# A change to a kernel

A Trainium2 kernel in raw Bass for eight cores. Each change is traced through the code before it is run; then its result is given, and at the end why.

## The inputs

From the reference program:

~~~python
kernel_name = 'mk_adj_ffn_d1_adj_r2_beff75'
_drawn_inputs = setup_inputs
def setup_inputs(seed: int=0):
    np.random.seed(seed)
    _w = jnp.asarray
    def _rec_inputs():
        import jax
        import jax.numpy as jnp
        _gk = jax.random.key(seed)
        x = -0.0002928 + 1 * jax.random.normal(jax.random.fold_in(_gk, 1), (4096, 256), jnp.float32)
        _a = jax.random.bernoulli(jax.random.fold_in(_gk, 2), 0.000488281, (4096, 4096))
        _a = jnp.logical_or(_a, jnp.swapaxes(_a, -1, -2))
        _a = jnp.logical_or(_a, jnp.eye(4096, dtype=bool))
        _af = _a.astype(jnp.float32)
        _af = _af * jax.random.uniform(jax.random.fold_in(_gk, 3), (4096, 4096), jnp.float32, 0.05, 5.41998)
        adj = _af
        return (x, adj)
    x, adj = _rec_inputs()
    def _L0_gnn_setup():
        import jax, jax.numpy as jnp
        import numpy as np
        N = 4096
        D = 256
        EPS = 1e-12
        key = jax.random.key(seed)
        k1, k2 = jax.random.split(key)
        cur = jax.random.normal(k1, (N, D), dtype=jnp.float32)
        incidence_m = jax.random.normal(k2, (N, N), dtype=jnp.float32)
        return {'cur': cur, 'incidence_m': incidence_m}
    _L0_gnn_all = _L0_gnn_setup()
    _L0_gnn_in = {k: v for k, v in _L0_gnn_all.items() if k in ()}
    del _L0_gnn_all
    def _L0_ffn_setup():
        import jax, jax.numpy as jnp
        import numpy as np
        MAX_THRESHOLD = 0.25
        B, S, D, E = (8, 2048, 256, 8)
        key = jax.random.key(seed)
        ks = jax.random.split(key, 5)
        scale = 1.0 / np.sqrt(D)
        return {'inputs': jax.random.normal(ks[0], (B, S, D), dtype=jnp.float32), 'W_gate': jax.random.normal(ks[1], (D, E), dtype=jnp.float32) * scale, 'b_gate': jnp.zeros((E,), dtype=jnp.float32), 'W_thr': jax.random.normal(ks[2], (D, 1), dtype=jnp.float32) * scale, 'b_thr': jnp.zeros((1,), dtype=jnp.float32), 'W_exp': jax.random.normal(ks[3], (E, D, D), dtype=jnp.float32) * scale, 'b_exp': jnp.zeros((E, D), dtype=jnp.float32)}
    _L0_ffn_all = _L0_ffn_setup()
    _L0_ffn_in = {k: v for k, v in _L0_ffn_all.items() if k in ('W_gate', 'b_gate', 'W_thr', 'b_thr', 'W_exp', 'b_exp')}
    del _L0_ffn_all
    return {'x': x, 'adj': adj, 'L0_ffn_W_gate': _L0_ffn_in['W_gate'], 'L0_ffn_b_gate': _L0_ffn_in['b_gate'], 'L0_ffn_W_thr': _L0_ffn_in['W_thr'], 'L0_ffn_b_thr': _L0_ffn_in['b_thr'], 'L0_ffn_W_exp': _L0_ffn_in['W_exp'], 'L0_ffn_b_exp': _L0_ffn_in['b_exp']}
def setup_inputs(seed=0):
    import zlib
    import numpy as np
    out = dict(_drawn_inputs(seed))
    spreads = {'L0_ffn_b_gate': (0.0, 0.1), 'L0_ffn_b_exp': (0.0, 0.1)}
    factors = {}
    for name, (base, spread) in spreads.items():
        noise = np.random.default_rng([zlib.crc32(name.encode()), seed]).standard_normal(out[name].shape)
        drawn = base * np.exp(spread * noise) if base else spread * noise
        out[name] = jnp.asarray(drawn.astype(out[name].dtype))
    for name, factor in factors.items():
        out[name] = (out[name] * factor).astype(out[name].dtype)
    return out
~~~

## The kernel

This version passes the check below. Parts that the changes do not touch are left out, as marked.

~~~python
from contextlib import ExitStack
import numpy as np
import concourse.bass as bass
import concourse.mybir as mybir
from concourse.bass_utils import run_bass_kernel_spmd
F32 = mybir.dt.float32
F32R = mybir.dt.float32r
BF16 = mybir.dt.bfloat16
ALU = mybir.AluOpType
ACT = mybir.ActivationFunctionType
AX = mybir.AxisListType
P = 128
CORES = 8
N = 4096
D = 256
E = 8
LN_EPS = 1e-5
NORM_EPS = 1e-12
MAX_THRESHOLD = 0.25
ROWS = N // CORES
G = ROWS // P
J = N // P
DH = D // P
ONES = 2
DX = D + ONES
NG = E + 1
NGP = NG + 1
PAIR = 2
PAIRS = E // PAIR
W_QUARTERS = 4
B_LOW = 32
B_ROWS = B_LOW + PAIRS
ROW_PAIR = 2
STAT = 3
SHARED = 3
JOINED = SHARED
CHUNK = 2
CHUNKS = J // CHUNK
WIDTH = CHUNK * SHARED * P
TILE = 1024
TILE_BLOCKS = TILE // P
TILES = J // TILE_BLOCKS
SIZE = [WIDTH] * CHUNKS + [TILE] * TILES
STEPS = len(SIZE)
FIRST_UNIT = [sum(SIZE[:s]) // P for s in range(STEPS + 1)]
RING = 24
ADJ_RING = 4
X_RING = 8
def place(s):
    first = FIRST_UNIT[s] % RING * P
    assert first + SIZE[s] <= RING * P
    return slice(first, first + SIZE[s])
def steps_over(s):
    return min(n for n in range(s + 1) if FIRST_UNIT[n] >= FIRST_UNIT[s + 1] - RING)
BATCHES = (tuple(range(SHARED)), (JOINED,))
EXPERTS = [(g, q) for batch in BATCHES for q in range(PAIRS) for g in batch]
LAST = len(EXPERTS) - 1
TILE_LOAD_AT = (1, 3, 5, 7)
OTHERS_LOAD_AT = 6
OWN_LOAD_AT = 10
W_LOAD_AT = (13, 15)
SIGNS_AT = (2, 4, 6, 7)
COUNT_JOINED_AT = 7
BOUND_JOINED_AT = 9
INVERSE_JOINED_AT = 11
DIAG_AT = 10
SPREAD_AT = 9
SCALE_MASK_AT = (11, 11, 13, 14)
JOIN_AT = (12, 12, 14, 15)
GATE_HIGH_AT = 8
GATE_LOW_AT = 8
B_HIGH_AT = 9
B_LOW_AT = 12
WARM_UP = 24
TURN_AT = (24, 28)
def build_program():
    nc = bass.Bass("TRN2", target_bir_lowering=False)
    x_all = nc.dram_tensor("x_all", [P, J // ROW_PAIR, D * ROW_PAIR], F32, kind="ExternalInput").ap()
    x_own = nc.dram_tensor("x_own", [P, G, D], F32, kind="ExternalInput").ap()
    adj_shared = nc.dram_tensor("adj_shared", [P, CHUNKS, WIDTH], F32, kind="ExternalInput").ap()
    adj_joined = nc.dram_tensor("adj_joined", [P, TILES, TILE], F32, kind="ExternalInput").ap()
    w_exp = nc.dram_tensor("w_exp", [P, DH, E * D], F32, kind="ExternalInput").ap()
    b_exp = nc.dram_tensor("b_exp", [PAIRS, PAIR * D], F32, kind="ExternalInput").ap()
    gate = nc.dram_tensor("gate", [P, DH, NG], F32, kind="ExternalInput").ap()
    gate_b = nc.dram_tensor("gate_b", [1, NG], F32, kind="ExternalInput").ap()
    out = nc.dram_tensor("out", [P, G, D], F32, kind="ExternalOutput").ap()
    with ExitStack() as ctx:
        def sb(name, shape, dt=F32):
            return ctx.enter_context(nc.sbuf_tensor(name, shape, dt))
        def sem(name):
            return ctx.enter_context(nc.semaphore(name))
        x_in = sb("x_in", [P, X_RING, CHUNK * D])
        adj_in = sb("adj_in", [P, ADJ_RING, WIDTH])
        adj_tile = sb("adj_tile", [P, TILES, TILE])
        xn_hi = sb("xn_hi", [P, J, DX], F32R)
        xn_lo = sb("xn_lo", [P, J, D], F32R)
        adj_hi = sb("adj_hi", [P, RING * P], F32R)
        adj_lo = sb("adj_lo", [P, RING * P], F32R)
        mask = sb("mask", [P, RING * P], F32R)
        w_hi = sb("w_hi", [P, DH, E * D], F32R)
        w_lo = sb("w_lo", [P, DH, E * D], F32R)
        scratch = sb("scratch", [P, J * P], BF16)
        idle_in = scratch[:, 0:512]
        signs = scratch
        mask_scaled = scratch[:, :].bitcast(F32)
        work = sb("work", [P, SHARED, D])
        b_in = work[:, :, :].rearrange("p g d -> p (g d)")[:, 0:PAIR * D]
        rows = b_in.rearrange("p (q i) -> p q i", q=PAIRS)
# ... lines 109 to 117 left out
        minus_half = sb("minus_half", [P, J])
# ... lines 119 to 121 left out
        count = sb("count", [P, G])
        count_least = sb("count_least", [P, G])
        inv_norm = sb("inv_norm", [P, G])
        inv_diag = sb("inv_diag", [P, P])
        degree = sb("degree", [P, G])
        inv_degree = sb("inv_degree", [P, G])
        masked_scale = sb("masked_scale", [P, G])
# ... lines 129 to 147 left out
        bank = [ctx.enter_context(nc.psum_tensor(f"bank{k}", [P, 512], F32)) for k in range(8)]
        agg = [bank[0], bank[2], bank[4], bank[6]]
        agg_m = [bank[1], bank[3], bank[5]]
# ... lines 151 to 155 left out
        FFN_BANKS = (2, 4, 5, 0, 1, 3)
        LAST_BANK = 6
        x_landed = [sem(f"x_landed{k}") for k in range(CHUNKS)]
        adj_landed = [sem(f"adj_landed{s}") for s in range(STEPS)]
        w_landed = [sem(f"w_landed{q}") for q in range(W_QUARTERS)]
# ... lines 161 to 173 left out
        xn_lo_ready = sem("xn_lo_ready")
# ... lines 175 to 184 left out
        w_hi_ready = sem("w_hi_ready")
        w_lo_ready = sem("w_lo_ready")
# ... lines 187 to 194 left out
        bounded = sem("bounded")
        inverse_joined = sem("inverse_joined")
        inverse_ready = sem("inverse_ready")
        degree_ready = sem("degree_ready")
        inv_degree_ready = sem("inv_degree_ready")
        counted = sem("counted")
        masked_scale_ready = sem("masked_scale_ready")
# ... lines 202 to 223 left out
        CONSTS = 7
        DEV_STEPS = 4
        def blocks_of(k):
            return slice(k * CHUNK, (k + 1) * CHUNK)
        def arrived(s):
            return adj_in[:, s % ADJ_RING, :] if s < CHUNKS else adj_tile[:, s - CHUNKS, :]
        def x_landing(k):
            return x_in[:, k % X_RING, :]
        def x_chunk(k):
            return x_landing(k).rearrange("p (d t) -> p t d", t=ROW_PAIR)
        def groups_of(b):
            return slice(BATCHES[b][0], BATCHES[b][-1] + 1)
        def combined_by(n):
            return PAIR * (n + 1)
        def w_place(q):
            return x_in[:, 2 * q:2 * q + 2, :].rearrange("p k e -> p (k e)")
        def w_quarter(t, q):
            h, part = divmod(q, 2)
            return t[:, h, part * TILE:(part + 1) * TILE]
        block = ctx.enter_context(nc.Block())
        @block.sync
        def _(sp):
            def load_x(k):
                if k >= X_RING:
                    sp.wait_ge(xn_lo_ready, k - X_RING + 1)
                sp.dma_start(x_landing(k), x_all[:, k, :]).then_inc(x_landed[k], 16)
            def load_adj(k):
                if k >= ADJ_RING:
                    sp.wait_ge(adj_lo_ready, k - ADJ_RING + 1)
                    sp.wait_ge(mask_ready, k - ADJ_RING + 1)
                sp.dma_start(arrived(k), adj_shared[:, k, :]).then_inc(adj_landed[k], 16)
            def load_tile(i):
                sp.dma_start(arrived(CHUNKS + i), adj_joined[:, i, :]).then_inc(adj_landed[CHUNKS + i], 16)
            def load_w(q):
                sp.wait_ge(xn_lo_ready, CHUNKS - X_RING + 2 * q + 2)
                sp.dma_start(w_place(q), w_quarter(w_exp, q)).then_inc(w_landed[q], 16)
            load_x(0)
            for k in range(CHUNKS):
                if k + 1 < CHUNKS:
                    load_x(k + 1)
                load_adj(k)
                if k in TILE_LOAD_AT:
                    load_tile(TILE_LOAD_AT.index(k))
                if k in W_LOAD_AT:
                    load_w(W_LOAD_AT.index(k))
                if k == OTHERS_LOAD_AT:
                    sp.wait_ge(b_zeroed, 1)
                    for row in (0, B_LOW):
                        sp.dma_start(b_in[row:row + PAIRS, :], b_exp).then_inc(b_landed, 16)
                    sp.wait_ge(gate_zeroed, 1)
                    sp.dma_start(gate_raw[:, :, 0:NG], gate).then_inc(gate_landed, 16)
                    sp.dma_start(gate_bias[:, :], gate_b.to_broadcast([P, NG])).then_inc(gate_b_landed, 16)
                if k == OWN_LOAD_AT:
                    sp.dma_start(x1[:, :, :], x_own).then_inc(own_landed, 16)
            for q in range(len(W_LOAD_AT), W_QUARTERS):
                load_w(q)
            for g in range(G):
                sp.wait_ge(combined, combined_by(EXPERTS.index((g, PAIRS - 1))))
                sp.dma_start(out[:, g, :], x1[:, g, :]).then_inc(stored, 16)
            sp.wait_ge(stored, 16 * G)
        @block.gpsimd
        def _(pool):
            nc.gpsimd.memset(minus_half[:, :], -0.5).then_inc(const_step, 1)
            nc.gpsimd.memset(sign_bias[:, :], -2.0 ** -120).then_inc(const_step, 1)
            nc.gpsimd.memset(ones[:, :], 1.0).then_inc(const_step, 1)
            nc.gpsimd.memset(ones_16[:, :], 1.0).then_inc(const_step, 1)
            nc.gpsimd.memset(half_16[:, 0:ONES], 0.5).then_inc(const_step, 1)
            nc.gpsimd.memset(half_16[:, ONES:2 * ONES], N / 2 / P).then_inc(const_step, 1)
            nc.gpsimd.memset(xn_hi[:, :, D:DX].bitcast(F32), 1.0).then_inc(ones_ready, 1)
            nc.gpsimd.memset(ident[:, :], 0.0)
            nc.gpsimd.memset(gate_raw[:, :, :], 0.0).then_inc(gate_zeroed, 1)
            nc.gpsimd.memset(b_in, 0.0).then_inc(b_zeroed, 1)
            def deviations(k):
                b = blocks_of(k)
                done = DEV_STEPS * k
                pool.wait_ge(stats0_done, k + 1)
                nc.gpsimd.tensor_scalar(rstd0[:, b], stats0[:, b, 2], 1 / D, LN_EPS, ALU.mult, ALU.add).then_inc(dev0_step, 1)
                nc.gpsimd.tensor_scalar(shift0[:, b], stats0[:, b, 1], -1.0, 0.0, ALU.mult, ALU.add).then_inc(dev0_step, 1)
                pool.wait_ge(dev0_step, done + 2)
                nc.gpsimd.tensor_tensor(rstd0[:, b], rstd0[:, b], minus_half[:, b], ALU.pow).then_inc(dev0_step, 1)
                pool.wait_ge(dev0_step, done + 3)
                nc.gpsimd.tensor_tensor(shift0[:, b], shift0[:, b], rstd0[:, b], ALU.mult).then_inc(dev0_step, 1)
            def b_low():
                part = b_parts[B_LOW:B_ROWS, :]
                pool.wait_ge(b_hi_ready, 1)
                pool.wait_ge(dev0_step, DEV_STEPS * (B_LOW_AT + 1))
                nc.gpsimd.tensor_tensor(part, b_in[B_LOW:B_ROWS, :], part.bitcast(F32), ALU.subtract).then_inc(b_parts_ready, 1)
                pool.wait_ge(b_parts_ready, 1)
            def pick_rows():
                pool.wait_ge(b_parts_ready, 1)
                nc.gpsimd.memset(rows, 0.0).then_inc(rows_step, 1)
                for i, row in enumerate((0, B_LOW)):
                    pool.wait_ge(rows_step, i + 1)
                    nc.gpsimd.affine_select(out=rows, in_=rows, compare_op=ALU.not_equal, fill=1.0, base=-row,
                                            pattern=[[-1, PAIRS], [0, P]], channel_multiplier=1).then_inc(rows_step, 1)
            def inverse_norms(groups):
                return nc.gpsimd.tensor_tensor(inv_norm[:, groups], count_least[:, groups],
                                               minus_half[:, 0:groups.stop - groups.start], ALU.pow)
            def inverse_deviation(g):
                pool.wait_ge(var_ready, g + 1)
                nc.gpsimd.tensor_scalar(rstd[:, g:g + 1], mean_var[:, g, 1:2], LN_EPS, None, ALU.add).then_inc(eps_added, 1)
                pool.wait_ge(eps_added, g + 1)
                nc.gpsimd.tensor_tensor(rstd[:, g:g + 1], rstd[:, g:g + 1], minus_half[:, 0:1], ALU.pow).then_inc(rstd_ready, 1)
            for k in range(CHUNKS):
                deviations(k)
                if k == 4:
                    nc.gpsimd.affine_select(out=ident[:, :], in_=ident[:, :], compare_op=ALU.not_equal, fill=1.0, base=0,
                                            pattern=[[-1, P]], channel_multiplier=1).then_inc(const_step, 1)
                if k == INVERSE_JOINED_AT:
                    pool.wait_ge(bound_joined, 1)
                    inverse_norms(slice(JOINED, G)).then_inc(inverse_joined, 1)
                if k == B_LOW_AT:
                    b_low()
            pick_rows()
            pool.wait_ge(bounded, SHARED)
            inverse_norms(groups_of(0)).then_inc(inverse_ready, 1)
            for g in range(G):
                inverse_deviation(g)
        @block.scalar
        def _(act):
            def high(s):
                if s < CHUNKS:
                    act.wait_ge(adj_landed[s], 16)
                else:
                    act.wait_ge(joined, s - CHUNKS + 1)
                if steps_over(s):
                    act.wait_ge(step_done, steps_over(s))
                nc.scalar.activation(adj_hi[:, place(s)], arrived(s), ACT.Copy).then_inc(adj_hi_ready, 1)
            def normalise_x(k):
                act.wait_ge(dev0_step, DEV_STEPS * (k + 1))
                for t in range(CHUNK):
                    j = k * CHUNK + t
                    part = x_chunk(k)[:, t, :]
                    nc.scalar.activation(part, part, ACT.Identity, bias=shift0[:, j:j + 1], scale=rstd0[:, j:j + 1]
                                         ).then_inc(xn_ready, 1)
                act.wait_ge(xn_ready, (k + 1) * CHUNK)
                nc.scalar.activation(xn_hi[:, blocks_of(k), 0:D], x_chunk(k), ACT.Copy).then_inc(xn_hi_ready, 1)
            def signs_of(i):
                act.wait_ge(adj_landed[CHUNKS + i], 16)
                if i == 0:
                    act.wait_ge(step_done, 1)
                nc.scalar.activation(signs[:, i * TILE:(i + 1) * TILE], arrived(CHUNKS + i), ACT.Sign,
                                     bias=sign_bias[:, 0:1], scale=2.0 ** 100).then_inc(signs_ready, 1)
            def gate_high():
                act.wait_ge(gate_landed, 16)
                nc.scalar.activation(gate_hi, gate_raw[:, :, :], ACT.Copy).then_inc(gate_hi_ready, 1)
            def b_high():
                act.wait_ge(b_landed, 32)
                nc.scalar.activation(b_parts[:, :], b_in, ACT.Copy).then_inc(b_hi_ready, 1)
            def pair_rows():
                act.wait_ge(rows_step, 3)
                nc.scalar.activation(b_rows[:, :, :], rows, ACT.Copy).then_inc(b_rows_ready, 1)
            def w_high(q):
                act.wait_ge(w_landed[q], 16)
                nc.scalar.activation(w_quarter(w_hi, q), w_place(q), ACT.Copy).then_inc(w_hi_ready, 1)
            def turn_high(g):
                act.wait_ge(x2_turned, g + 1)
                nc.scalar.activation(x2_hi[:, g, :], turned[g], ACT.Copy).then_inc(x2_hi_ready, 1)
            def exponents(b):
                act.wait_ge(top_ready, b + 1)
                for g in BATCHES[b]:
                    nc.scalar.activation(expd[:, g, 0:E], logits[:, g, 0:E], ACT.Exp, bias=minus_top[:, g:g + 1],
                                         accum_out=total[:, g:g + 1])
                nc.scalar.activation(expd[:, groups_of(b), E:NG], logits[:, groups_of(b), E:NG], ACT.Tanh, scale=-0.5
                                     ).then_inc(exp_ready, 1)
            def choose(b):
                act.wait_ge(bias_ready, b + 1)
                for g in BATCHES[b]:
                    nc.scalar.activation(weight[:, g, :], expd[:, g, 0:E], ACT.Relu, bias=thr_bias[:, g:g + 1],
                                         scale=2 / MAX_THRESHOLD, accum_out=wsum[:, 0, g:g + 1]).then_inc(chosen, 1)
            act.wait_ge(const_step, 2)
            nc.scalar.activation(table_out[:, :], sign_bias[:, :], ACT.Exp)
            high(0)
            for k in range(CHUNKS):
                normalise_x(k)
                if k + 1 < CHUNKS:
                    high(k + 1)
                if k in SIGNS_AT:
                    signs_of(SIGNS_AT.index(k))
                if k == GATE_HIGH_AT:
                    gate_high()
                if k == B_HIGH_AT:
                    b_high()
            w_high(0)
            w_high(1)
            high(CHUNKS)
            pair_rows()
            w_high(2)
            high(CHUNKS + 1)
            w_high(3)
            high(CHUNKS + 2)
            high(CHUNKS + 3)
            for g in BATCHES[0]:
                turn_high(g)
            exponents(0)
            choose(0)
            turn_high(JOINED)
            exponents(1)
            choose(1)
        @block.vector
        def _(dve):
            def statistics_x(k):
                dve.wait_ge(x_landed[k], 16)
                pair = stats0[:, blocks_of(k), :].rearrange("p t i -> p (t i)")
                nc.vector.bn_stats(pair, x_landing(k)).then_inc(stats0_done, 1)
            def low_x(k):
                dve.wait_ge(xn_hi_ready, k + 1)
                nc.vector.tensor_tensor(xn_lo[:, blocks_of(k), :], x_chunk(k), xn_hi[:, blocks_of(k), 0:D].bitcast(F32),
                                        ALU.subtract).then_inc(xn_lo_ready, 1)
            def masks(k):
                dve.wait_ge(adj_landed[k], 16)
                if steps_over(k):
                    dve.wait_ge(step_done, steps_over(k))
                nc.vector.tensor_scalar(mask[:, place(k)], arrived(k), 0.0, None, ALU.is_gt).then_inc(mask_ready, 1)
            def low(s):
                dve.wait_ge(adj_hi_ready, s + 1)
                if steps_over(s):
                    dve.wait_ge(step_done, steps_over(s))
                nc.vector.tensor_tensor(adj_lo[:, place(s)], arrived(s), adj_hi[:, place(s)].bitcast(F32), ALU.subtract
                                        ).then_inc(adj_lo_ready, 1)
            def bound_joined_count():
                dve.wait_ge(sign_sum_ready, 1)
                nc.vector.tensor_scalar(count_least[:, JOINED:G], sign_sum[:, 0:1], NORM_EPS ** 2, None, ALU.max
                                        ).then_inc(bound_joined, 1)
            def diagonal():
                dve.wait_ge(const_step, CONSTS)
                dve.wait_ge(inverse_joined, 1)
                nc.vector.tensor_scalar(inv_diag[:, :], ident[:, :], inv_norm[:, JOINED:G], None, ALU.mult
                                        ).then_inc(diag_ready, 1)
            def blocks(t):
                return t.rearrange("p (b r) -> p b r", r=P)
            def scaled(i):
                return mask_scaled[:, i % 2 * TILE:(i % 2 + 1) * TILE]
            def scale_mask(i):
                dve.wait_ge(spread_ready, 1)
                if i >= 2:
                    dve.wait_ge(joined, i - 1)
                along = inv_spread.unsqueeze(1).to_broadcast([P, TILE_BLOCKS, P])
                nc.vector.scalar_tensor_tensor(blocks(scaled(i)), blocks(arrived(CHUNKS + i)), 0.0, along, ALU.is_gt, ALU.mult
                                               ).then_inc(mask_scaled_ready, 1)
            def join(i):
                dve.wait_ge(mask_scaled_ready, i + 1)
                nc.vector.tensor_tensor(arrived(CHUNKS + i), arrived(CHUNKS + i), scaled(i), ALU.add).then_inc(joined, 1)
            def w_low(q):
                dve.wait_ge(w_hi_ready, q + 1)
                nc.vector.tensor_tensor(w_quarter(w_lo, q), w_place(q), w_quarter(w_hi, q).bitcast(F32), ALU.subtract
                                        ).then_inc(w_lo_ready, 1)
            def gate_low():
                dve.wait_ge(gate_hi_ready, 1)
                nc.vector.tensor_tensor(gate_lo, gate_raw[:, :, :], gate_hi.bitcast(F32), ALU.subtract
                                        ).then_inc(gate_lo_ready, 1)
            def bound_counts():
                dve.wait_ge(step_done, CHUNKS)
                for g in BATCHES[0]:
                    nc.vector.tensor_scalar(count_least[:, g:g + 1], agg_m[g][:, D:D + 1], NORM_EPS ** 2, None, ALU.max
                                            ).then_inc(bounded, 1)
            def counts():
                for g in BATCHES[0]:
                    nc.vector.tensor_copy(count[:, g:g + 1], agg_m[g][:, D:D + 1]).then_inc(counted, 1)
            def degrees():
                dve.wait_ge(counted, SHARED)
                dve.wait_ge(inverse_ready, 1)
                for g in BATCHES[0]:
                    nc.vector.scalar_tensor_tensor(degree[:, g:g + 1], count[:, g:g + 1], inv_norm[:, g:g + 1],
                                                   agg[g][:, D:D + 1], ALU.mult, ALU.add).then_inc(degree_ready, 1)
            def inverse_degrees():
                dve.wait_ge(degree_ready, SHARED)
                groups = groups_of(0)
                nc.vector.reciprocal(inv_degree[:, groups], degree[:, groups]).then_inc(inv_degree_ready, 1)
                dve.wait_ge(inv_degree_ready, 1)
                nc.vector.tensor_tensor(masked_scale[:, groups], inv_degree[:, groups], inv_norm[:, groups], ALU.mult
                                        ).then_inc(masked_scale_ready, 1)
            def inverse_degree_joined():
                dve.wait_ge(step_done, STEPS)
                nc.vector.reciprocal(inv_degree[:, JOINED:G], agg[JOINED][:, D:D + 1]).then_inc(inv_degree_ready, 1)
            def add_first(g):
                if g == 0:
                    dve.wait_ge(own_landed, 16)
                nc.vector.scalar_tensor_tensor(x1[:, g, :], agg[g][:, 0:D], inv_degree[:, g:g + 1], x1[:, g, :],
                                               ALU.mult, ALU.add).then_inc(added_first, 1)
            def add_masked(g):
                dve.wait_ge(masked_scale_ready, 1)
                dve.wait_ge(added_first, g + 1)
                nc.vector.scalar_tensor_tensor(x1[:, g, :], agg_m[g][:, 0:D], masked_scale[:, g:g + 1], x1[:, g, :],
                                               ALU.mult, ALU.add).then_inc(added, 1)
            def add_joined():
                dve.wait_ge(inv_degree_ready, 2)
                nc.vector.scalar_tensor_tensor(x1[:, JOINED, :], agg[JOINED][:, 0:D], inv_degree[:, JOINED:G],
                                               x1[:, JOINED, :], ALU.mult, ALU.add).then_inc(added, 1)
            def statistics(g):
                dve.wait_ge(added, g + 1)
                nc.vector.bn_stats(stats[:, g, :], x1[:, g, :]).then_inc(stats_ready, 1)
            def variance(g):
                dve.wait_ge(stats_ready, g + 1)
                nc.vector.bn_aggr(mean_var[:, g, :], stats[:, g, :]).then_inc(var_ready, 1)
            def normalise(g):
                dve.wait_ge(rstd_ready, g + 1)
                if g == 0:
                    dve.wait_ge(b_rows_ready, 1)
                if g == JOINED:
                    dve.wait_ge(x2_turned, 1)
                nc.vector.tensor_scalar(work[:, g % SHARED, :], x1[:, g, :], mean_var[:, g, 0:1], rstd[:, g:g + 1],
                                        ALU.subtract, ALU.mult).then_inc(xn2_ready, 1)
            def turn_low(g):
                dve.wait_ge(x2_hi_ready, g + 1)
                nc.vector.tensor_tensor(x2_lo[:, g, :], turned[g], x2_hi[:, g, :].bitcast(F32), ALU.subtract
                                        ).then_inc(x2_lo_ready, 1)
            def top(b):
                groups, n = groups_of(b), len(BATCHES[b])
                if b == 0:
                    dve.wait_ge(gate_b_landed, 16)
# ... lines 535 to 545 left out
            def thresholds(b):
                groups = groups_of(b)
                dve.wait_ge(exp_ready, b + 1)
                nc.vector.scalar_tensor_tensor(thr_bias[:, groups], expd[:, groups, E], 1.0, total[:, groups],
                                               ALU.subtract, ALU.mult).then_inc(bias_ready, 1)
            def weights(b):
                groups = groups_of(b)
                dve.wait_ge(chosen, groups.stop)
                nc.vector.scalar_tensor_tensor(wsum[:, 1, groups], wsum[:, 0, groups], 0.0, wsum[:, 0, groups],
                                               ALU.is_equal, ALU.add).then_inc(guarded, 1)
                dve.wait_ge(guarded, b + 1)
                nc.vector.reciprocal(wsum[:, 2, groups], wsum[:, 1, groups]).then_inc(inv_wsum_ready, 1)
                dve.wait_ge(inv_wsum_ready, b + 1)
                for g in BATCHES[b]:
                    nc.vector.tensor_scalar(weight_n[:, g, :], weight[:, g, :], wsum[:, 2, g:g + 1], None, ALU.mult
                                            ).then_inc(weights_ready, 1)
            def combine(n):
                g, q = EXPERTS[n]
                dve.wait_ge(weights_ready, g + 1)
                for i in range(PAIR):
                    e = q * PAIR + i
                    products = bank[FFN_BANKS[n % len(FFN_BANKS)]][:, i * D:(i + 1) * D]
                    if n == LAST:
                        products = bank[LAST_BANK if i else FFN_BANKS[n % len(FFN_BANKS)]][:, 0:D]
                        dve.wait_ge(experts_ready, n + i + 1)
                    elif i == 0:
# ... lines 572 to 574 left out
                    elif (g, q - 1) in EXPERTS:
                        dve.wait_ge(combined, combined_by(EXPERTS.index((g, q - 1))))
                    nc.vector.scalar_tensor_tensor(x1[:, g, :], products, weight_n[:, g, e:e + 1], x1[:, g, :],
                                                   ALU.mult, ALU.add).then_inc(combined, 1)
            nc.vector.memset(idle_in, 0.0).then_inc(idle_zeroed, 1)
            statistics_x(0)
            statistics_x(1)
            for k in range(CHUNKS):
                masks(k)
                low(k)
                if k + 2 < CHUNKS:
                    statistics_x(k + 2)
                low_x(k)
                if k == BOUND_JOINED_AT:
                    bound_joined_count()
                if k == DIAG_AT:
                    diagonal()
                for i in range(TILES):
                    if k == SCALE_MASK_AT[i]:
                        scale_mask(i)
                for i in range(TILES):
                    if k == JOIN_AT[i]:
                        join(i)
                if k == GATE_LOW_AT:
                    gate_low()
            w_low(0)
            w_low(1)
            low(CHUNKS)
            w_low(2)
            low(CHUNKS + 1)
            bound_counts()
            counts()
            w_low(3)
            low(CHUNKS + 2)
            degrees()
            inverse_degrees()
            add_first(0)
            add_first(1)
            add_masked(0)
            add_first(2)
            statistics(0)
            add_masked(1)
            variance(0)
            low(CHUNKS + 3)
            statistics(1)
            add_masked(2)
            variance(1)
            statistics(2)
            normalise(0)
            variance(2)
            normalise(1)
            turn_low(0)
            normalise(2)
            turn_low(1)
            turn_low(2)
            inverse_degree_joined()
            add_joined()
            statistics(JOINED)
            variance(JOINED)
            top(0)
            normalise(JOINED)
            thresholds(0)
            weights(0)
            combine(0)
            turn_low(JOINED)
            for n in range(1, 4):
                combine(n)
# ... lines 642 to 645 left out
            weights(1)
            for n in range(6, len(EXPERTS)):
                combine(n)
        @block.tensor
        def _(pe):
            def multiply_tile(s, j, at, g):
                a_hi, a_lo, m = (t[:, place(s).start + at:place(s).start + at + P] for t in (adj_hi, adj_lo, mask))
                x_hi, x_lo = xn_hi[:, j, :], xn_lo[:, j, :]
                start, stop = j == 0, j == J - 1
                nc.tensor.matmul(agg[g][:, 0:DX], a_hi, x_hi, start=start, stop=False)
                nc.tensor.matmul(agg[g][:, 0:D], a_hi, x_lo, start=False, stop=False)
                mm = nc.tensor.matmul(agg[g][:, 0:DX], a_lo, x_hi, start=False, stop=stop)
                if g != JOINED:
                    nc.tensor.matmul(agg_m[g][:, 0:DX], m, x_hi, start=start, stop=False)
                    mm = nc.tensor.matmul(agg_m[g][:, 0:D], m, x_lo, start=False, stop=stop)
                if at + P == SIZE[s]:
                    mm.then_inc(step_done, 1)
            def count_signs():
                pe.wait_ge(signs_ready, TILES)
                nc.tensor.matmul(sign_sum, ones_16[:, :], half_16[:, ONES:2 * ONES], start=True, stop=False)
                for j in range(J):
                    mm = nc.tensor.matmul(sign_sum, signs[:, j * P:(j + 1) * P], half_16[:, 0:ONES],
                                          start=False, stop=(j == J - 1))
                mm.then_inc(sign_sum_ready, 1)
            def spread():
                pe.wait_ge(bound_joined, 1)
                pe.wait_ge(diag_ready, 1)
                nc.tensor.matmul(inv_spread, ones[:, :], inv_diag[:, :], start=True, stop=True).then_inc(spread_ready, 1)
            def turn(g):
                pe.wait_ge(xn2_ready, g + 1)
                if g == 0:
                    pe.wait_ge(joined, TILES)
                elif g == 1:
                    pe.wait_ge(added, 1)
                elif g == JOINED:
                    pe.wait_ge(x2_lo_ready, 1)
                for h in range(DH):
                    mm = nc.tensor.transpose(turned[g][:, h * P:(h + 1) * P], work[:, g % SHARED, h * P:(h + 1) * P], ident[:, :])
                mm.then_inc(x2_turned, 1)
            def gates(b):
                if b == 0:
                    pe.wait_ge(gate_lo_ready, 1)
                    pe.wait_ge(added, 2)
                pe.wait_ge(x2_lo_ready, groups_of(b).stop)
                for k, g in enumerate(BATCHES[b]):
                    at = k * 2 * NGP
# ... lines 692 to 697 left out
            def multiply(o, g, at):
                q, first = divmod(at.start, PAIR * D)
                nc.tensor.matmul(o, b_rows[:, q, :], b_parts[:, first:first + at.stop - at.start], start=True, stop=False)
                parts = [(a, w, h) for h in range(DH) for a, w in ((x2_lo, w_hi), (x2_hi, w_lo), (x2_hi, w_hi))]
                for i, (a, w, h) in enumerate(parts):
                    mm = nc.tensor.matmul(o, a[:, g, h * P:(h + 1) * P], w[:, h, at], start=False, stop=(i == len(parts) - 1))
                return mm
            def experts(n):
                g, q = EXPERTS[n]
                if n == 0:
                    pe.wait_ge(b_rows_ready, 1)
                    pe.wait_ge(b_parts_ready, 1)
                    pe.wait_ge(w_lo_ready, W_QUARTERS)
                    pe.wait_ge(added, SHARED)
                pe.wait_ge(x2_lo_ready, g + 1)
                ring = len(FFN_BANKS)
# ... lines 714 to 722 left out
                if n < LAST:
                    multiply(o[:, :], g, slice(q * PAIR * D, (q + 1) * PAIR * D)).then_inc(experts_ready, 1)
                    return
                e = q * PAIR
                multiply(o[:, 0:D], g, slice(e * D, (e + 1) * D)).then_inc(experts_ready, 1)
                pe.wait_ge(added, G)
                multiply(bank[LAST_BANK][:, 0:D], g, slice((e + 1) * D, (e + 2) * D)).then_inc(experts_ready, 1)
            pe.wait_ge(idle_zeroed, 1)
            for _ in range(WARM_UP):
                nc.tensor.matmul(idle_out, idle_in[:, 0:P], idle_in, start=True, stop=True)
            pe.wait_ge(ones_ready, 1)
            for k in range(CHUNKS):
                pe.wait_ge(mask_ready, k + 1)
                pe.wait_ge(adj_lo_ready, k + 1)
                pe.wait_ge(xn_lo_ready, k + 1)
                for t in range(CHUNK):
                    for g in range(SHARED):
# ... lines 740 to 767 left out
    w_exp = np.asarray(L0_ffn_W_exp)
# ... lines 769 to 790 left out
~~~

## The check

Each version is built for the chip and then run in the instruction-level simulator with its race detector on. The run must end, and the outputs must be finite and agree with the reference within bounds. A version can fail by a data race, a semaphore race, a deadlock, NaN or inf, wrong values, a read of memory that it has not written, or a refusal by the build. The simulator fills memory that was never written with NaN and refuses most reads of bytes that still belong to an earlier tile.

## Change 1, to the kernel above

~~~diff
--- before.py
+++ after.py
@@ -45,7 +45,7 @@
 FIRST_UNIT = [sum(SIZE[:s]) // P for s in range(STEPS + 1)]
 RING = 24
 ADJ_RING = 4
-X_RING = 8
+X_RING = 6
 def place(s):
     first = FIRST_UNIT[s] % RING * P
     assert first + SIZE[s] <= RING * P
@@ -55,23 +55,25 @@
 BATCHES = (tuple(range(SHARED)), (JOINED,))
 EXPERTS = [(g, q) for batch in BATCHES for q in range(PAIRS) for g in batch]
 LAST = len(EXPERTS) - 1
-TILE_LOAD_AT = (1, 3, 5, 7)
-OTHERS_LOAD_AT = 6
-OWN_LOAD_AT = 10
-W_LOAD_AT = (13, 15)
-SIGNS_AT = (2, 4, 6, 7)
+TILE_LOAD_AT = (3, 4, 5, 6)
+W_LOAD_AT = (2, 5, 9, 11)
+OTHERS_LOAD_AT = 7
+OWN_LOAD_AT = 12
+SIGNS_AT = (3, 5, 6, 7)
+W_HIGH_AT = (3, 6, 10, 12)
+W_LOW_AT = (3, 6, 10, 13)
 COUNT_JOINED_AT = 7
 BOUND_JOINED_AT = 9
 INVERSE_JOINED_AT = 11
 DIAG_AT = 10
 SPREAD_AT = 9
-SCALE_MASK_AT = (11, 11, 13, 14)
-JOIN_AT = (12, 12, 14, 15)
+SCALE_MASK_AT = (11, 11, 12, 13)
+JOIN_AT = (12, 12, 13, 14)
 GATE_HIGH_AT = 8
 GATE_LOW_AT = 8
 B_HIGH_AT = 9
 B_LOW_AT = 12
-WARM_UP = 24
+WARM_UP = 36
 TURN_AT = (24, 28)
 def build_program():
     nc = bass.Bass("TRN2", target_bir_lowering=False)
@@ -90,6 +92,7 @@
         def sem(name):
             return ctx.enter_context(nc.semaphore(name))
         x_in = sb("x_in", [P, X_RING, CHUNK * D])
+        w_in = sb("w_in", [P, TILE])
         adj_in = sb("adj_in", [P, ADJ_RING, WIDTH])
         adj_tile = sb("adj_tile", [P, TILES, TILE])
         xn_hi = sb("xn_hi", [P, J, DX], F32R)
@@ -235,8 +238,6 @@
             return slice(BATCHES[b][0], BATCHES[b][-1] + 1)
         def combined_by(n):
             return PAIR * (n + 1)
-        def w_place(q):
-            return x_in[:, 2 * q:2 * q + 2, :].rearrange("p k e -> p (k e)")
         def w_quarter(t, q):
             h, part = divmod(q, 2)
             return t[:, h, part * TILE:(part + 1) * TILE]
@@ -255,17 +256,16 @@
             def load_tile(i):
                 sp.dma_start(arrived(CHUNKS + i), adj_joined[:, i, :]).then_inc(adj_landed[CHUNKS + i], 16)
             def load_w(q):
-                sp.wait_ge(xn_lo_ready, CHUNKS - X_RING + 2 * q + 2)
-                sp.dma_start(w_place(q), w_quarter(w_exp, q)).then_inc(w_landed[q], 16)
-            load_x(0)
+                if q > 0:
+                    sp.wait_ge(w_lo_ready, q)
+                sp.dma_start(w_in[:, :], w_quarter(w_exp, q)).then_inc(w_landed[q], 16)
             for k in range(CHUNKS):
-                if k + 1 < CHUNKS:
-                    load_x(k + 1)
+                load_x(k)
                 load_adj(k)
+                if k in W_LOAD_AT:
+                    load_w(W_LOAD_AT.index(k))
                 if k in TILE_LOAD_AT:
                     load_tile(TILE_LOAD_AT.index(k))
-                if k in W_LOAD_AT:
-                    load_w(W_LOAD_AT.index(k))
                 if k == OTHERS_LOAD_AT:
                     sp.wait_ge(b_zeroed, 1)
                     for row in (0, B_LOW):
@@ -275,8 +275,6 @@
                     sp.dma_start(gate_bias[:, :], gate_b.to_broadcast([P, NG])).then_inc(gate_b_landed, 16)
                 if k == OWN_LOAD_AT:
                     sp.dma_start(x1[:, :, :], x_own).then_inc(own_landed, 16)
-            for q in range(len(W_LOAD_AT), W_QUARTERS):
-                load_w(q)
             for g in range(G):
                 sp.wait_ge(combined, combined_by(EXPERTS.index((g, PAIRS - 1))))
                 sp.dma_start(out[:, g, :], x1[:, g, :]).then_inc(stored, 16)
@@ -316,9 +314,8 @@
                     pool.wait_ge(rows_step, i + 1)
                     nc.gpsimd.affine_select(out=rows, in_=rows, compare_op=ALU.not_equal, fill=1.0, base=-row,
                                             pattern=[[-1, PAIRS], [0, P]], channel_multiplier=1).then_inc(rows_step, 1)
-            def inverse_norms(groups):
-                return nc.gpsimd.tensor_tensor(inv_norm[:, groups], count_least[:, groups],
-                                               minus_half[:, 0:groups.stop - groups.start], ALU.pow)
+            def inverse_norm(g):
+                return nc.gpsimd.tensor_tensor(inv_norm[:, g:g + 1], count_least[:, g:g + 1], minus_half[:, 0:1], ALU.pow)
             def inverse_deviation(g):
                 pool.wait_ge(var_ready, g + 1)
                 nc.gpsimd.tensor_scalar(rstd[:, g:g + 1], mean_var[:, g, 1:2], LN_EPS, None, ALU.add).then_inc(eps_added, 1)
@@ -331,12 +328,13 @@
                                             pattern=[[-1, P]], channel_multiplier=1).then_inc(const_step, 1)
                 if k == INVERSE_JOINED_AT:
                     pool.wait_ge(bound_joined, 1)
-                    inverse_norms(slice(JOINED, G)).then_inc(inverse_joined, 1)
+                    inverse_norm(JOINED).then_inc(inverse_joined, 1)
                 if k == B_LOW_AT:
                     b_low()
             pick_rows()
-            pool.wait_ge(bounded, SHARED)
-            inverse_norms(groups_of(0)).then_inc(inverse_ready, 1)
+            for g in BATCHES[0]:
+                pool.wait_ge(bounded, g + 1)
+                inverse_norm(g).then_inc(inverse_ready, 1)
             for g in range(G):
                 inverse_deviation(g)
         @block.scalar
@@ -375,7 +373,10 @@
                 nc.scalar.activation(b_rows[:, :, :], rows, ACT.Copy).then_inc(b_rows_ready, 1)
             def w_high(q):
                 act.wait_ge(w_landed[q], 16)
-                nc.scalar.activation(w_quarter(w_hi, q), w_place(q), ACT.Copy).then_inc(w_hi_ready, 1)
+                nc.scalar.activation(w_quarter(w_hi, q), w_in[:, :], ACT.Copy).then_inc(w_hi_ready, 1)
+            def count_of(g):
+                act.wait_ge(bounded, SHARED)
+                nc.scalar.activation(count[:, g:g + 1], agg_m[g][:, D:D + 1], ACT.Copy).then_inc(counted, 1)
             def turn_high(g):
                 act.wait_ge(x2_turned, g + 1)
                 nc.scalar.activation(x2_hi[:, g, :], turned[g], ACT.Copy).then_inc(x2_hi_ready, 1)
@@ -393,24 +394,22 @@
                                          scale=2 / MAX_THRESHOLD, accum_out=wsum[:, 0, g:g + 1]).then_inc(chosen, 1)
             act.wait_ge(const_step, 2)
             nc.scalar.activation(table_out[:, :], sign_bias[:, :], ACT.Exp)
-            high(0)
             for k in range(CHUNKS):
                 normalise_x(k)
-                if k + 1 < CHUNKS:
-                    high(k + 1)
+                high(k)
+                if k in W_HIGH_AT:
+                    w_high(W_HIGH_AT.index(k))
                 if k in SIGNS_AT:
                     signs_of(SIGNS_AT.index(k))
                 if k == GATE_HIGH_AT:
                     gate_high()
                 if k == B_HIGH_AT:
                     b_high()
-            w_high(0)
-            w_high(1)
             high(CHUNKS)
             pair_rows()
-            w_high(2)
             high(CHUNKS + 1)
-            w_high(3)
+            for g in BATCHES[0]:
+                count_of(g)
             high(CHUNKS + 2)
             high(CHUNKS + 3)
             for g in BATCHES[0]:
@@ -466,7 +465,7 @@
                 nc.vector.tensor_tensor(arrived(CHUNKS + i), arrived(CHUNKS + i), scaled(i), ALU.add).then_inc(joined, 1)
             def w_low(q):
                 dve.wait_ge(w_hi_ready, q + 1)
-                nc.vector.tensor_tensor(w_quarter(w_lo, q), w_place(q), w_quarter(w_hi, q).bitcast(F32), ALU.subtract
+                nc.vector.tensor_tensor(w_quarter(w_lo, q), w_in[:, :], w_quarter(w_hi, q).bitcast(F32), ALU.subtract
                                         ).then_inc(w_lo_ready, 1)
             def gate_low():
                 dve.wait_ge(gate_hi_ready, 1)
@@ -477,21 +476,17 @@
                 for g in BATCHES[0]:
                     nc.vector.tensor_scalar(count_least[:, g:g + 1], agg_m[g][:, D:D + 1], NORM_EPS ** 2, None, ALU.max
                                             ).then_inc(bounded, 1)
-            def counts():
-                for g in BATCHES[0]:
-                    nc.vector.tensor_copy(count[:, g:g + 1], agg_m[g][:, D:D + 1]).then_inc(counted, 1)
-            def degrees():
+            def degree_of(g):
                 dve.wait_ge(counted, SHARED)
-                dve.wait_ge(inverse_ready, 1)
-                for g in BATCHES[0]:
-                    nc.vector.scalar_tensor_tensor(degree[:, g:g + 1], count[:, g:g + 1], inv_norm[:, g:g + 1],
-                                                   agg[g][:, D:D + 1], ALU.mult, ALU.add).then_inc(degree_ready, 1)
-            def inverse_degrees():
-                dve.wait_ge(degree_ready, SHARED)
-                groups = groups_of(0)
-                nc.vector.reciprocal(inv_degree[:, groups], degree[:, groups]).then_inc(inv_degree_ready, 1)
-                dve.wait_ge(inv_degree_ready, 1)
-                nc.vector.tensor_tensor(masked_scale[:, groups], inv_degree[:, groups], inv_norm[:, groups], ALU.mult
+                dve.wait_ge(inverse_ready, g + 1)
+                nc.vector.scalar_tensor_tensor(degree[:, g:g + 1], count[:, g:g + 1], inv_norm[:, g:g + 1],
+                                               agg[g][:, D:D + 1], ALU.mult, ALU.add).then_inc(degree_ready, 1)
+            def inverse_degree(g):
+                dve.wait_ge(degree_ready, g + 1)
+                nc.vector.reciprocal(inv_degree[:, g:g + 1], degree[:, g:g + 1]).then_inc(inv_degree_ready, 1)
+            def scale_of_masked(g):
+                dve.wait_ge(inv_degree_ready, g + 1)
+                nc.vector.tensor_tensor(masked_scale[:, g:g + 1], inv_degree[:, g:g + 1], inv_norm[:, g:g + 1], ALU.mult
                                         ).then_inc(masked_scale_ready, 1)
             def inverse_degree_joined():
                 dve.wait_ge(step_done, STEPS)
@@ -499,15 +494,16 @@
             def add_first(g):
                 if g == 0:
                     dve.wait_ge(own_landed, 16)
+                dve.wait_ge(inv_degree_ready, g + 1)
                 nc.vector.scalar_tensor_tensor(x1[:, g, :], agg[g][:, 0:D], inv_degree[:, g:g + 1], x1[:, g, :],
                                                ALU.mult, ALU.add).then_inc(added_first, 1)
             def add_masked(g):
-                dve.wait_ge(masked_scale_ready, 1)
+                dve.wait_ge(masked_scale_ready, g + 1)
                 dve.wait_ge(added_first, g + 1)
                 nc.vector.scalar_tensor_tensor(x1[:, g, :], agg_m[g][:, 0:D], masked_scale[:, g:g + 1], x1[:, g, :],
                                                ALU.mult, ALU.add).then_inc(added, 1)
             def add_joined():
-                dve.wait_ge(inv_degree_ready, 2)
+                dve.wait_ge(inv_degree_ready, G)
                 nc.vector.scalar_tensor_tensor(x1[:, JOINED, :], agg[JOINED][:, 0:D], inv_degree[:, JOINED:G],
                                                x1[:, JOINED, :], ALU.mult, ALU.add).then_inc(added, 1)
             def statistics(g):
@@ -581,10 +577,12 @@
             statistics_x(1)
             for k in range(CHUNKS):
                 masks(k)
-                low(k)
                 if k + 2 < CHUNKS:
                     statistics_x(k + 2)
                 low_x(k)
+                low(k)
+                if k in W_LOW_AT:
+                    w_low(W_LOW_AT.index(k))
                 if k == BOUND_JOINED_AT:
                     bound_joined_count()
                 if k == DIAG_AT:
@@ -597,32 +595,34 @@
                         join(i)
                 if k == GATE_LOW_AT:
                     gate_low()
-            w_low(0)
-            w_low(1)
             low(CHUNKS)
-            w_low(2)
             low(CHUNKS + 1)
             bound_counts()
-            counts()
-            w_low(3)
+            degree_of(0)
+            inverse_degree(0)
+            scale_of_masked(0)
+            add_first(0)
+            degree_of(1)
+            add_masked(0)
+            inverse_degree(1)
+            statistics(0)
+            scale_of_masked(1)
+            variance(0)
             low(CHUNKS + 2)
-            degrees()
-            inverse_degrees()
-            add_first(0)
             add_first(1)
-            add_masked(0)
+            degree_of(2)
+            add_masked(1)
+            inverse_degree(2)
+            statistics(1)
+            scale_of_masked(2)
+            variance(1)
+            normalise(0)
+            low(CHUNKS + 3)
             add_first(2)
-            statistics(0)
-            add_masked(1)
-            variance(0)
-            low(CHUNKS + 3)
-            statistics(1)
+            normalise(1)
             add_masked(2)
-            variance(1)
             statistics(2)
-            normalise(0)
             variance(2)
-            normalise(1)
             turn_low(0)
             normalise(2)
             turn_low(1)
~~~

### Trace

1. Hunks in order.
- X_RING goes from 8 to 6, so `x_in` has 6 slots.
- Schedule constants: TILE_LOAD_AT (3,4,5,6), W_LOAD_AT (2,5,9,11), OTHERS_LOAD_AT 7, OWN_LOAD_AT 12, SIGNS_AT (3,5,6,7), new W_HIGH_AT (3,6,10,12) and W_LOW_AT (3,6,10,13), SCALE_MASK_AT (11,11,12,13), JOIN_AT (12,12,13,14), WARM_UP 36.
- New buffer `w_in` [P, 1024] F32. `w_place` is removed.
- SP: `load_w` waits on `w_lo_ready`, `load_x(k)` no longer runs one ahead, and the trailing `load_w` loop goes.
- Pool: `inverse_norm(g)` is per group, and `inverse_ready` counts to 3.
- ACT: `high(k)` comes after `normalise_x(k)`, `w_high` moves inside the loop, and `count_of` reads `agg_m` (banks 1, 3, 5).
- DVE: per-group degree functions, `low_x` before `low`, `w_low` inside the loop, and a new tail order.

2. Space. `x_in` loses 2 slots of 2 KiB each, which is 4 KiB per partition. `w_in` adds 1024 × 4 B = 4 KiB. The sum does not change.

3. x ring. Does slot reuse have an order? `load_x(6)` runs `sp.wait_ge(xn_lo_ready, k - X_RING + 1)`, which is 1. That is `low_x(0)`, the last reader of slot 0. It waits on `xn_hi_ready`, and ACT's earlier work on the slot leads to that. For k=15 the wait is 10, which is `low_x(9)`, and 15 and 9 share slot 3. Closed.

4. `w_in` ring of one. `load_w(q)` waits `w_lo_ready >= q`, so quarter q-1 has been read by `w_low(q-1)`. That read itself waited for `w_high(q-1)` through `w_hi_ready`. The memory order is sound. What remains is whether each wait can be met, since SP and DVE each run their program in order.

5. First trips. SP issues x0, adj0, x1, adj1, x2, adj2 and w0, with no waits. SP k=3 issues x3, adj3 and tile 0. SP k=4 waits `adj_lo_ready >= 1` and `mask_ready >= 1`. DVE k=0 is `masks(0)`, `statistics_x(2)`, `low_x(0)`, `low(0)`. It needs x2, which was issued without a wait. This moves.

6. `load_w(1)`, at SP k=5, waits `w_lo_ready >= 1`. That increment is `w_low(0)`, at the end of DVE k=3. Before it DVE needs `statistics_x(5)`. SP k=5 issues `load_x(5)` ahead of `load_w(1)`, so x5 lands. ACT k=3 runs `w_high(0)`, whose w0 was sent at SP k=2. `signs_of(0)` follows it and needs tile 0 (SP k=3) and `step_done >= 1`, which PE gives. This closes.

7. `load_w(2)`, at SP k=9, waits `w_lo_ready >= 2`, given by `w_low(1)` at the end of DVE k=6. DVE k=6 needs `statistics_x(8)`, and x8 was issued at SP k=8, before this wait. ACT `high(6)` needs `step_done >= 3`, which PE reaches from DVE trips 0 to 2. This closes.

8. `load_w(3)`, at SP k=11. The order on SP is `load_x(11)`, `load_adj(11)`, then `load_w(3)` with `sp.wait_ge(w_lo_ready, 3)`. Only after that comes k=12 with `load_x(12)`. The third increment of `w_lo_ready` comes from `w_low(2)`, where W_LOW_AT gives k=10.

   DVE k=10 in code order is `masks(10)`; `if k + 2 < CHUNKS: statistics_x(k + 2)`, where 12 < 16 gives `statistics_x(12)`; `low_x(10)`; `low(10)`; `w_low(2)`. `statistics_x(12)` begins with `dve.wait_ge(x_landed[12], 16)`, and only `load_x(12)` raises that semaphore.

   Is there another source for either count? `w_lo_ready` is incremented only in `w_low`, and its calls before that point are k=3 and k=6, so it stands at 2. `x_landed[12]` has one DMA. SP therefore waits for DVE's `w_low(2)`, and DVE waits for SP's `load_x(12)`. This is a cycle that does not depend on timing. In the old code `load_x` ran one ahead, and the weight loads waited on `xn_lo_ready` instead.

9. Mask scaling. `scale_mask(i)` for i >= 2 waits `joined >= i - 1`. At DVE k=12 the first inner loop calls `scale_mask(2)`, because SCALE_MASK_AT[2] is 12, and it waits `joined >= 1`. `join(0)` and `join(1)` are also at k=12, but in the second inner loop, after the wait on the same engine. `joined` has one incrementing line, in `join`, and no join has run at k ≤ 11. DVE would wait for its own later instruction. This is a second certain hang, behind the one in step 8. With the old values `scale_mask(2)` at 13 followed the joins at 12.

10. Diagonal. DVE k=10 waits `inverse_joined`, which Pool gives at k=11 after `deviations(11)`. That needs `stats0_done >= 12`, from `statistics_x(11)` at DVE k=9. x11 is issued at SP k=11 before `load_w(3)`. `bound_joined` is at DVE k=9. No cycle there.

11. Signs. Tiles 0 to 3 are issued at SP k=3,4,5,6, and their signs are taken at ACT k=3,5,6,7. Each is satisfied. The place of `count_signs` in the PE loop is in lines left out.

12. Tail. `inverse_ready` reaches 3, `degree_of(g)` waits g+1, and `masked_scale_ready` and `inv_degree_ready` rise per group. `add_joined` waits G = 4, which is 3 plus the joined one. `count_of` waits `bounded >= 3`, and DVE's next reads of those banks wait `counted >= 3`, so ACT and DVE do not meet in banks 1, 3 and 5. At that time PE writes `agg[3]`, bank 6. `count_of` is an ACT read of PSUM into SBUF, which the Trainium skill allows. `normalise(0)` waits `b_rows_ready` before it overwrites `work`. No fault found here, and execution does not get this far.

13. Weighing. No unordered access was found ahead of the stall. The first fault met is the SP and DVE cycle around `load_w(3)`, `x_landed[12]` and `w_lo_ready >= 3`, and it holds on every schedule. Behind it stands the wait inside `scale_mask(2)`. The expected outcome is a run that stops with SP at k=11 and DVE at k=10, a deadlock.

Verdict before the run: it deadlocks (chance of passing: 2 in 100).

### Result

The version deadlocked.

~~~text
DeadlockException: Deadlock detected!
simulate(): machine quiescent with 5 timeline(s) still parked — deadlock:
  Core 0: DVE waits for SP, SP waits for DVE.
  Core 0: DVE is stuck at I-605 (EventSemaphore, just before kernel.py:427): x_landed12 (Sem112) is 0 and must be >= 16. SP I-110 (DMACopy, kernel.py:250) would add 16, but comes 3 instructions after I-107, where SP is stuck.
  Core 0: SP is stuck at I-107 (EventSemaphore, just before kernel.py:261): w_lo_ready (Sem165) is 2 and must be >= 3. DVE I-613 (TensorTensor, kernel.py:468) would add 1, but comes 8 instructions after I-605, where DVE is stuck; 1 more instruction would add to it.
  Core 0: PE is stuck at I-1304 (EventSemaphore, just before kernel.py:673): diag_ready (Sem160) is 0 and must be >= 1. DVE I-616 (TensorScalarPtr, kernel.py:450) would add 1, but comes 11 instructions after I-605, where DVE is stuck.
  Core 0: ACT is stuck at I-419 (EventSemaphore, just before kernel.py:355): dev0_step (Sem150) is 48 and must be >= 52. PL I-241 (TensorScalarPtr, kernel.py:298) would add 1, but comes 1 instruction after I-240, where PL is stuck; 15 more instructions would add to it.
  Core 0: PL is stuck at I-240 (EventSemaphore, just before kernel.py:298): stats0_done (Sem149) is 12 and must be >= 13. DVE I-606 (BNStats, kernel.py:427) would add 1, but comes 1 instruction after I-605, where DVE is stuck; 3 more instructions would add to it.
~~~

## Trying a fix

Step 8 found it: `SP` at I-107 needs `w_lo_ready` 3, `DVE` at I-605 needs `x_landed12`, and each increment lies behind the other wait. `load_w(3)` must follow `load_x(12)`. Step 9's self-wait in `scale_mask(2)` needs the same kind of mend: a trip after `join(0)`.

~~~diff
--- before.py
+++ after.py
@@ -57,5 +57,5 @@
 LAST = len(EXPERTS) - 1
 TILE_LOAD_AT = (3, 4, 5, 6)
-W_LOAD_AT = (2, 5, 9, 11)
+W_LOAD_AT = (2, 5, 9, 12)
 OTHERS_LOAD_AT = 7
 OWN_LOAD_AT = 12
@@ -68,5 +68,5 @@
 DIAG_AT = 10
 SPREAD_AT = 9
-SCALE_MASK_AT = (11, 11, 12, 13)
+SCALE_MASK_AT = (11, 11, 13, 13)
 JOIN_AT = (12, 12, 13, 14)
 GATE_HIGH_AT = 8
~~~

At k=12 SP issues `load_x(12)` before `load_w(3)`, so DVE trip 10 reaches `w_low(2)`. The fourth quarter still precedes `w_high(3)` at ACT k=12 and `w_low(3)` at DVE k=13. `scale_mask(2)` at 13 follows `join(0)` and `join(1)` at 12, and `scale_mask(3)` finds `joined` at 2. No count or space changes. The risk left is a fault in the reordered tail, whose bank map is partly left out; it reads as ordered, so a pass is likely. Chance of passing: 88 in 100.

The patched version passed the check.

The run confirms that the two moved constants end both hangs in the simulator; the patched version was not run on a chip. The patch cures them and adds no wait. It gives up one chunk of lead for `load_w(3)` and one trip for `scale_mask(2)`. The two hunks were not run apart. "needs the same kind of mend: a trip after `join(0)`" is too strong: putting the `join` loop first would also order them. "`load_w(3)` must follow `load_x(12)`" is too strong as well: calling `w_low(2)` before `statistics_x(12)` in DVE trip 10 would also break the cycle.

## Why change 1 failed

The rule comes from the code and the message: each engine meets its waits in program order, and two waits on two engines never end when the missing increment of each lies behind the other. The rule for one engine is the same: a wait never ends when the increments it still needs all come later on the engine that waits. Before the change, `load_x` ran one chunk ahead. A chip would hang too: the Trainium skill's page on debugging hangs names unsatisfiable semaphore waits as a cause.

The trace in hindsight. The forecast of a deadlock was right, and by the real cause. Step 8 decided it, and the message prints the same pair.

Step 9's second hang follows from the code but was not reached in the failing run. The patched version does not have it, since `scale_mask(2)` now follows both joins at k=12, and its pass does not show that hang by itself.

Step 11 left the place of `count_signs` open, as those lines are left out. PE parked at `diag_ready` and DVE at k=10, past `bound_joined_count`, settle that doubt for the failing version. The tail in step 12 ran first in the patched version and passed, in line with what that step found. Steps 8 and 9 hold.

To carry over. When loads are rescheduled and a prefetch distance is cut, write out for each in-order engine what stands before the awaited increment in its trip, and check that the issuing queue has already sent every load which those instructions need. Do the same for waits and increments split over two loops on one engine.
